# A change to a kernel

A Trainium2 kernel in Tile for eight cores. Each change is traced through the code before it is run; then its result is given, and at the end why.

## The inputs

From the reference program:

~~~python
kernel_name = 'mk_adaln_ffn_d1_seqx_r8_3f3190'
~~~

The reference program's inputs, by name, type and shape, before any split over the cores:

~~~text
x: bfloat16 [8, 256, 128]
cond_8: bfloat16 [8, 8]
L0_cond_skill_gate: bfloat16 [8, 128, 512]
L0_cond_skill_up: bfloat16 [8, 128, 512]
L0_cond_skill_down: bfloat16 [8, 512, 128]
L0_cond_shared_gate: bfloat16 [128, 512]
L0_cond_shared_up: bfloat16 [128, 512]
L0_cond_shared_down: bfloat16 [512, 128]
L0_ffn_shared_w1: bfloat16 [256, 128]
L0_ffn_shared_w2: bfloat16 [128, 256]
L0_ffn_expert_w1: bfloat16 [8, 256, 128]
L0_ffn_expert_w2: bfloat16 [8, 128, 256]
L0_ffn_router_w: bfloat16 [8, 128]
L0_ffn_ln_gamma: bfloat16 [128]
L0_ffn_ln_beta: bfloat16 [128]
~~~

## The kernel

This version passes the check below.

~~~python
from concourse import bass, mybir
from concourse.libnrt import ArmIdentity
from concourse.masks import make_identity
from concourse.kernels.custom_comms.operand import get_peer_info
BF = mybir.dt.bfloat16
F32 = mybir.dt.float32
U32 = mybir.dt.uint32
ACT = mybir.ActivationFunctionType
ALU = mybir.AluOpType
AX = mybir.AxisListType
ENG = mybir.EngineType
CORES = ("core_a", "core_b", "hbm")
def input_shard_spec():
    return {
        "x": (CORES, None, None),
        "cond_8": (CORES, None),
        "L0_ffn_expert_w1": (CORES, None, None),
        "L0_ffn_expert_w2": (CORES, None, None),
        "L0_ffn_shared_w1": (CORES, None),
        "L0_ffn_shared_w2": (CORES, None),
    }
def kernel(tc, ins, outs):
    nc = tc.nc
    ins = {k: v[:] for k, v in ins.items()}
    out = outs[0][:]
    PE, V, S, G, SP = nc.tensor, nc.vector, nc.scalar, nc.gpsimd, nc.sync
    skill = [ins["L0_cond_skill_" + n] for n in ("gate", "up", "down")]
    shared = [ins["L0_cond_shared_" + n] for n in ("gate", "up", "down")]
    arms = {}
    for k in range(128):
        a = ArmIdentity(k, n=128)
        arms[a.logical] = a
    with (
        tc.sbuf_pool(name="c", bufs=1) as cp,
        tc.sbuf_pool(name="w", bufs=4) as wp,
        tc.psum_pool(name="ps", bufs=2) as ps,
        tc.psum_pool(name="pa", bufs=1) as pa,
    ):
        wall = cp.tile([128, 8, 512], BF, name="wall")
        wall2 = cp.tile([128, 8, 64], BF, name="wall2")
        wloc = cp.tile([128, 512], BF, name="wloc")
        wloc2 = cp.tile([128, 64], BF, name="wloc2")
        osb = [cp.tile([128, 128], BF, name=f"osb{t}") for t in range(2)]
        gath = [cp.tile([32, 8, 4, 128], BF, name=f"gath{t}") for t in range(2)]
        own = cp.tile([32, 2, 4, 128], BF, name="own")
        lg = cp.tile([128, 8], BF, name="lg")
        x_sb = cp.tile([128, 256], BF, name="x_sb")
        raw = cp.tile([128, 768], BF, name="raw")
        mw = [[cp.tile([128, 512], BF, name=f"m{m}{n}") for n in "gud"] for m in range(3)]
        rw = cp.tile([128, 128], BF, name="rw")
        gam = cp.tile([128, 128], BF, name="gam")
        bet = cp.tile([128, 128], BF, name="bet")
        one = cp.tile([128, 128], BF, name="one")
        sm = cp.tile([128, 4], F32, name="sm")
        ident = cp.tile([128, 128], BF, name="ident")
        ident2 = cp.tile([128, 128], BF, name="ident2")
        iota = cp.tile([128, 8], U32, name="iota")
        mhalf = cp.tile([128, 1], F32, name="mhalf")
        warm = cp.tile([128, 1], F32, name="warm")
        qa = cp.tile([128, 768], BF, name="qa")
        qb = cp.tile([128, 768], BF, name="qb")
        wz = cp.tile([128, 512], BF, name="wz")
        cn = cp.tile([128, 4], F32, name="cn")
        sel = cp.tile([128, 6, 128], BF, name="sel")
        with tc.manual_schedule(engines={ENG.PE, ENG.DVE, ENG.Activation, ENG.Pool, ENG.SP}):
            make_identity(nc, ident[:])
            G.iota(iota[:], [[1, 8]], base=0, channel_multiplier=0)
            G.memset(mhalf[:], -0.5)
            G.dma_start(out=raw[0:32, 512:640], in_=ins["L0_ffn_shared_w1"])
            G.dma_start(out=raw[32:48, 512:768], in_=ins["L0_ffn_shared_w2"])
            SP.dma_start(out=lg[:], in_=ins["cond_8"].broadcast_to([128, 8]))
            SP.dma_start(out=x_sb[:], in_=ins["x"][0].rearrange("(p t) d -> p (t d)", t=2))
            SP.dma_start(out=raw[:, 0:256], in_=ins["L0_ffn_expert_w1"][0].rearrange("(p j) d -> p (j d)", j=2))
            SP.dma_start(out=mw[2][0][:], in_=shared[0])
            SP.dma_start(out=raw[:, 256:512], in_=ins["L0_ffn_expert_w2"][0])
            SP.dma_start(out=mw[2][1][:], in_=shared[1])
            V.memset(warm[:], 0.0)
            V.memset(wz[:].bitcast(U32), 0)
            V.memset(raw[0:32, 640:768], 0.0)
            V.memset(cn[:, 0:1], 0.5 / 256)
            V.memset(cn[:, 1:2], -0.5 / 256)
            V.memset(cn[0:32, 0:1], 0.5 / 128)
            V.memset(cn[0:32, 1:2], -0.5 / 128)
            V.memset(sm[:], 0.0)
            V.memset(one[:], 1.0)
            V.memset(sel[:].bitcast(U32), 0)
            V.memset(bet[:].bitcast(U32), 0)
            V.memset(rw[:].bitcast(U32), 0)
            V.memset(qa[:, 512:768].bitcast(U32), 0)
            V.memset(qb[:, 512:768].bitcast(U32), 0)
            cctx = tc.collective(
                replica_groups=[list(range(8))], shared_outs=[wall[:], wall2[:], gath[0][:], gath[1][:]], sems=4
            )
            with cctx as cc:
                s_w, s_w2, s_o = cc.sems[0], cc.sems[1], cc.sems[2:]
                S.activation(warm[:], warm[:], ACT.Gelu_apprx_tanh)
                mx = cp.tile([128, 8], BF, name="mx")
                ix = cp.tile([128, 8], U32, name="ix")
                df = cp.tile([128, 1], F32, name="df")
                th = cp.tile([128, 1], F32, name="th")
                wt = cp.tile([128, 2], F32, name="wt")
                V.max(out=mx[:], in_=lg[:])
                V.max_index(out=ix[:], in_max=mx[:], in_values=lg[:])
                V.tensor_tensor(out=df[:], in0=mx[:, 0:1], in1=mx[:, 1:2], op=ALU.subtract)
                def skill_src(n, v):
                    src = skill[n][bass.ds(v, 1)]
                    return (
                        src.rearrange("o h i -> (o h) i") if n < 2
                        else src.rearrange("o (p c) h -> (o p) (c h)", c=4)
                    )
                for e, eng in ((0, SP), (1, G)):
                    v = eng.value_load(ix[0:1, e : e + 1], min_val=0, max_val=7)
                    for n in range(3):
                        if e == 0 and n == 2:
                            SP.dma_start(out=rw[0:8, :], in_=ins["L0_ffn_router_w"])
                            SP.dma_start(out=bet[0:1, :], in_=ins["L0_ffn_ln_beta"].unsqueeze(0))
                            SP.dma_start(out=mw[2][2][:], in_=shared[2].rearrange("(p c) h -> p (c h)", c=4))
                        eng.dma_start(out=mw[e][n][:], in_=skill_src(n, v))
                SP.dma_start(out=gam[:], in_=ins["L0_ffn_ln_gamma"].unsqueeze(0).broadcast_to([128, 128]))
                wps = pa.tile([128, 512], F32, name="wps", tag="f")
                def spin(n, cols=512):
                    for _ in range(n):
                        PE.matmul(wps[:, :cols], lhsT=wz[:, 0:128], rhs=wz[:, :cols], start=True, stop=True)
                spin(5)
                xT = cp.tile([128, 256], BF, name="xT")
                ptx = pa.tile([128, 2, 128], BF, name="ptx", tag="pt")
                for t in range(2):
                    PE.transpose(ptx[:, t, :], x_sb[:, t * 128 : (t + 1) * 128], ident[:])
                hp = cp.tile([128, 4], F32, name="hp")
                hn = cp.tile([128, 4], F32, name="hn")
                junk = cp.tile([128, 256], BF, name="junk")
                def q_half(lo, hi, c):
                    V.tensor_scalar(hp[:, lo:hi], sm[:, lo:hi], c, 0.5e-5, ALU.mult, ALU.max)
                    V.tensor_scalar(hn[:, lo:hi], sm[:, lo:hi], -c, -0.5e-5, ALU.mult, ALU.min)
                def q_cmp(i, neg, W=V):
                    lo, hi = ((0, 128), (128, 256), (256, 512), (512, 768))[i]
                    P = 48 if i == 3 else 128
                    q, h, op = ((qa, hp, ALU.is_gt), (qb, hn, ALU.is_lt))[neg]
                    W.tensor_scalar(q[:P, lo:hi], raw[:P, lo:hi], h[:P, i : i + 1], h[:P, i : i + 1], op, ALU.mult)
                def q_mm(out_ap, sl, r0=0, r1=128):
                    for k, q in enumerate((qa, qb)):
                        PE.matmul(out_ap, lhsT=q[:, sl], rhs=ident2[:, r0:r1], start=(k == 0), stop=(k == 1))
                y = {}
                hids = {}
                gps, ups, gas, ubs = {}, {}, {}, {}
                def mm_g(m, t):
                    gps[m, t] = gp = ps.tile([128, 4, 128], F32, name="gp", tag="g")
                    for c in range(4):
                        PE.matmul(
                            gp[:, c, :], lhsT=mw[m][0][:, c:512:4], rhs=xT[:, t * 128 : (t + 1) * 128], start=True, stop=True
                        )
                def mm_u(m, t):
                    ups[m, t] = up = (ps if t or m == 2 else pa).tile(
                        [128, 4, 128], F32, name="up", tag="u" if t or m == 2 else ("y1", "f")[m]
                    )
                    for c in range(4):
                        PE.matmul(
                            up[:, c, :], lhsT=mw[m][1][:, c:512:4], rhs=xT[:, t * 128 : (t + 1) * 128], start=True, stop=True
                        )
                def gelu(m, t):
                    gas[m, t] = ga = wp.tile([128, 512], BF, name="ga", bufs=6)
                    S.activation(ga[:], gps[m, t][:].rearrange("p a b -> p (a b)"), ACT.Gelu_apprx_tanh)
                def ucopy(m, t):
                    ubs[m, t] = ub = wp.tile([128, 512], BF, name="ub", bufs=1)
                    S.activation(ub[:], ups[m, t][:].rearrange("p a b -> p (a b)"), ACT.Copy, scale=wt[:, m : m + 1])
                def mul(m, t, part=None):
                    if part in (None, 0):
                        hids[m, t] = wp.tile([128, 512], BF, name="hid", bufs=6)
                    c = slice(0, 512) if part is None else slice(part * 256, part * 256 + 256)
                    hv = hids[m, t][:, c]
                    u = ups[m, t][:].rearrange("p a b -> p (a b)")[:, c]
                    if (m, t) in ubs:
                        V.tensor_tensor(out=hv, in0=gas[m, t][:, c], in1=ubs[m, t][:, c], op=ALU.mult)
                    elif m == 2:
                        V.tensor_tensor(out=hv, in0=gas[m, t][:, c], in1=u, op=ALU.mult)
                    else:
                        V.scalar_tensor_tensor(hv, gas[m, t][:, c], wt[:, m : m + 1], u, ALU.mult, ALU.mult)
                def down(m, t, cs=(0, 1, 2, 3)):
                    if t not in y:
                        y[t] = pa.tile([128, 128], F32, name=f"y{t}", tag=f"y{t}")
                    for c in cs:
                        k = slice(c * 128, (c + 1) * 128)
                        PE.matmul(
                            y[t][:], lhsT=hids[m, t][:, k], rhs=mw[m][2][:, k],
                            start=(m == 2 and c == 0), stop=(m == 1 and c == 3),
                        )
                V.tensor_scalar(ident2[:], ident[:], 2.0, None, ALU.mult)
                V.tensor_reduce(
                    sm[:, 0:2], raw[:, 0:256].rearrange("p (j d) -> p j d", j=2), AX.X, ALU.add,
                    apply_absolute_value=True,
                )
                for t in range(2):
                    S.copy(
                        xT[:, t * 128 : (t + 1) * 128].rearrange("d (f e q) -> d e q f", f=2, e=2),
                        ptx[:, :, t * 64 : (t + 1) * 64].rearrange("d e (q f) -> d e q f", f=2),
                    )
                S.activation(junk[:48, :], raw[:48, 512:768], ACT.Abs, accum_out=sm[:48, 3:4])
                S.activation(junk[:], raw[:, 256:512], ACT.Abs, accum_out=sm[:, 2:3])
                S.activation(th[:], df[:], ACT.Tanh, scale=0.5)
                q_half(0, 2, 0.5 / 128)
                q_cmp(0, 0)
                q_cmp(0, 1)
                q_cmp(1, 0)
                q_cmp(1, 1)
                q_half(2, 3, 0.5 / 256)
                mm_g(2, 0)
                gelu(2, 0)
                mm_g(2, 1)
                gelu(2, 1)
                mm_u(2, 0)
                mm_u(2, 1)
                q_cmp(2, 1)
                q_cmp(2, 0)
                pq = pa.tile([128, 2, 128], F32, name="pq", tag="pt")
                hq = (hp, ALU.mult, 0.5e-5, ALU.max), (hn, ALU.mult, -0.5e-5, ALU.min)
                for k, (h, op0, lim, op1) in enumerate(hq):
                    G.tensor_scalar(h[:, 3:4], sm[:, 3:4], cn[:, k : k + 1], lim, op0, op1)
                q_cmp(3, 0, G)
                for j in range(2):
                    q_mm(pq[:, j, :], slice(j * 128, (j + 1) * 128))
                S.copy(wloc[:, 0:256], pq[:].rearrange("p a b -> p (a b)"))
                V.tensor_scalar(wt[:, 0:1], th[:], 0.5, 0.5, ALU.mult, ALU.add)
                mul(2, 0)
                mul(2, 1)
                V.tensor_scalar(wt[:, 1:2], th[:], -0.5, 0.5, ALU.mult, ALU.add)
                mm_g(0, 0)
                gelu(0, 0)
                pqb = pa.tile([128, 2, 128], F32, name="pqb", tag="y0")
                for j in range(2):
                    q_mm(pqb[:, j, :], slice(256 + j, 512, 2))
                mm_u(0, 0)
                S.copy(wloc[:, 256:512], pqb[:].rearrange("p a b -> p (a b)"))
                inc = cc.remote_dma_broadcast_einops(wall[:], wloc[:], remote_sem=s_w, repeat="R p f -> S p R f")
                q_cmp(3, 1, G)
                mm_g(1, 0)
                gelu(1, 0)
                mul(0, 0)
                mm_u(1, 0)
                mul(1, 0)
                mm_g(0, 1)
                gelu(0, 1)
                mm_u(0, 1)
                mul(0, 1)
                mm_g(1, 1)
                gelu(1, 1)
                mm_u(1, 1)
                rwp = pa.tile([128, 72], F32, name="rwp", tag="pt")
                PE.matmul(rwp[:, 64:72], lhsT=rw[:], rhs=ident[:, 0:8], start=True, stop=True)
                down(2, 0)
                down(0, 0)
                down(1, 0)
                rwT = cp.tile([128, 8], BF, name="rwT")
                S.copy(rwT[:], rwp[:, 64:72])
                ucopy(1, 1)
                q_mm(rwp[:, 0:48], slice(512, 640), 0, 48)
                q_mm(rwp[:, 48:64], slice(640, 768), 32, 48)
                down(2, 1)
                down(0, 1)
                st = cp.tile([128, 2, 6], F32, name="st")
                mv = cp.tile([128, 2, 2], F32, name="mv")
                ve = cp.tile([128, 2], F32, name="ve")
                rs = cp.tile([128, 2], F32, name="rs")
                cen = cp.tile([128, 2, 128], BF, name="cen")
                dg = cp.tile([128, 2, 128], BF, name="dg")
                hT = [cp.tile([128, 128], BF, name=f"hT{t}") for t in range(2)]
                gm = cp.tile([128, 2], F32, name="gm")
                oh = cp.tile([128, 2, 8], U32, name="oh")
                dgt = cp.tile([128, 2, 128], BF, name="dgt")
                def ln_stats(t):
                    V.bn_stats(st[:, t, :], y[t][:])
                    V.bn_aggr(mv[:, t, :], st[:, t, :])
                def ln_pow(t):
                    V.tensor_scalar(ve[:, t : t + 1], mv[:, t, 1:2], 1e-5, None, ALU.add)
                    G.tensor_tensor(out=rs[:, t : t + 1], in0=ve[:, t : t + 1], in1=mhalf[:], op=ALU.pow)
                def ln_cen(t):
                    V.scalar_tensor_tensor(cen[:, t, :], y[t][:], mv[:, t, 0:1], gam[:], ALU.subtract, ALU.mult)
                def ln_diag(t):
                    V.tensor_scalar(dg[:, t, :], ident[:], rs[:, t : t + 1], None, ALU.mult)
                pth = {}
                def ln_beta(t):
                    pth[t] = pa.tile([128, 128], F32, name=f"pth{t}", tag=("pt", "y1")[t])
                    PE.matmul(pth[t][:], lhsT=bet[:], rhs=one[:], start=True, stop=False)
                def ln_out(t):
                    p = pth[t]
                    PE.matmul(p[:], lhsT=cen[:, t, :], rhs=dg[:, t, :], start=False, stop=True)
                    (S.copy if t == 0 else V.tensor_copy)(hT[t][:], p[:])
                def router(t):
                    lp = pa.tile([128, 8], F32, name=f"lp{t}", tag="pt")[:]
                    m8, d8, t8, n8, e8 = (cp.tile([128, 8], F32, name=f"{n}{t}") for n in ("m8", "d8", "t8", "n8", "e8"))
                    i8 = cp.tile([128, 8], U32, name=f"i8{t}")
                    ss = cp.tile([128, 2], F32, name=f"ss{t}")
                    PE.matmul(lp, lhsT=hT[t][:], rhs=rwT[:], start=True, stop=True)
                    yield
                    V.max(out=m8[:], in_=lp)
                    yield
                    V.max_index(out=i8[:], in_max=m8[:], in_values=lp)
                    yield
                    V.tensor_tensor(out=d8[:], in0=lp, in1=m8[:, 0:1].broadcast_to([128, 8]), op=ALU.subtract)
                    S.activation(t8[:], d8[:], ACT.Tanh, scale=0.5)
                    yield
                    V.tensor_tensor(out=oh[:, t, :], in0=iota[:], in1=i8[:, 0:1].broadcast_to([128, 8]), op=ALU.is_equal)
                    yield
                    V.tensor_scalar(n8[:], t8[:], -1.0, 1.0, ALU.mult, ALU.add)
                    yield
                    V.reciprocal(n8[:], n8[:])
                    yield
                    V.scalar_tensor_tensor(e8[:], t8[:], 1.0, n8[:], ALU.add, ALU.mult, accum_out=ss[:, 0:1])
                    yield
                    V.reciprocal(gm[:, t : t + 1], ss[:, 0:1])
                    yield
                    G.tensor_scalar(dgt[:, t, :], ident[:], gm[:, t : t + 1], None, ALU.mult)
                    yield
                sv, ops = {}, {}
                zi = [0]
                def w1_of(e, j):
                    if e == 8:
                        return wsh[:, j * 128 : (j + 1) * 128]
                    return wall[:, e, j * 128 : (j + 1) * 128]
                def w2_of(e, j):
                    if e == 8:
                        return wall2[:, :, 32 + 16 * j : 48 + 16 * j]
                    return wall[:, e, 256 + j * 128 : 384 + j * 128]
                def zbank():
                    n = zi[0]
                    zi[0] += 1
                    return (pa if n % 3 == 2 else ps).tile([128, 2, 2, 128], F32, name="zp", tag=("g", "g", "y0")[n % 3])
                def ffn1(t, *es, split=False):
                    zp = zbank()
                    for k, e in enumerate(es):
                        for j in range(2):
                            PE.matmul(zp[:, k, j, :], lhsT=w1_of(e, j), rhs=hT[t][:], start=True, stop=True)
                    silu([(t, e) for e in es], zp, split)
                def shared1():
                    zp = zbank()
                    for t in range(2):
                        for j in range(2):
                            PE.matmul(zp[:, t, j, :], lhsT=w1_of(8, j), rhs=hT[t][:], start=True, stop=True)
                    silu([(0, 8), (1, 8)], zp)
                def silu(keys, zp, split=False):
                    s = wp.tile([128, 2, 2, 128], BF, name="s", bufs=10)
                    n = len(keys)
                    for c in [slice(k, k + 1) for k in range(n)] if split else [slice(0, n)]:
                        S.activation(s[:, c].rearrange("p a b c -> p (a b c)"), zp[:, c].rearrange("p a b c -> p (a b c)"), ACT.Silu)
                    for k, key in enumerate(keys):
                        sv[key] = s[:, k]
                fin = {}
                oi = [0]
                def fin_start(t):
                    fin[t] = pa.tile([128, 128], F32, name=f"fin{t}", tag=("f", "pt")[t])
                    PE.matmul(fin[t][:], lhsT=xT[:, t * 128 : (t + 1) * 128], rhs=ident[:], start=True, stop=False)
                def ffn2(t, *es):
                    n = oi[0]
                    oi[0] += 1
                    op = (pa if n % 3 == 2 else ps).tile([128, 2, 128], F32, name="op", tag=("u", "u", "y1")[n % 3])
                    for k, e in enumerate(es):
                        for j in range(2):
                            PE.matmul(op[:, k, :], lhsT=sv[t, e][:, j, :], rhs=w2_of(e, j), start=(j == 0), stop=(j == 1))
                    ops[t, es[0]] = op
                def pick(t, *es, at=0):
                    n = len(es)
                    V.copy_predicated(
                        sel[:, at : at + n], oh[:, t, es[0] : es[0] + n].unsqueeze(2).broadcast_to([128, n, 128]),
                        ops[t, es[0]][:, 0:n],
                    )
                def shared2(t):
                    for j in range(2):
                        PE.matmul(fin[t][:], lhsT=sv[t, 8][:, j, :], rhs=w2_of(8, j), start=False, stop=False)
                def finish(t):
                    acc = (4, 5, 2, 3) if t else (0, 1)
                    for k in acc:
                        PE.matmul(fin[t][:], lhsT=dgt[:, t, :], rhs=sel[:, k, :], start=False, stop=k == acc[-1])
                    S.copy(osb[t][:], fin[t][:])
                S.copy(wloc2[:], rwp[:, 0:64])
                S.activation(warm[:], warm[:], ACT.Silu)
                ln_beta(0)
                ln_stats(0)
                ln_pow(0)
                inc2 = cc.remote_dma_broadcast_einops(wall2[:], wloc2[:], remote_sem=s_w2, repeat="R p f -> S p R f")
                ln_cen(0)
                mul(1, 1)
                wps = ps.tile([128, 512], F32, name="wps2", tag="g")
                spin(2)
                down(1, 1)
                ln_diag(0)
                ln_out(0)
                ln_stats(1)
                ln_pow(1)
                cc.wait_inc(s_w, inc, acquire=[wall[:]])
                r0, r1 = router(0), router(1)
                def step(r, n=1):
                    for _ in range(n):
                        next(r)
                step(r0)
                ffn1(0, 0)
                step(r0)
                ln_cen(1)
                ffn1(0, 1, 2)
                step(r0, 3)
                ln_diag(1)
                ffn1(0, 3, 4)
                step(r0)
                ffn1(0, 5, 6)
                ln_beta(1)
                ln_out(1)
                step(r0)
                ffn2(0, 0)
                fin_start(0)
                pick(0, 0)
                step(r0)
                ffn1(0, 7)
                ffn2(0, 1, 2)
                step(r1, 2)
                pick(0, 1, 2)
                cc.wait_inc(s_w2, inc2, acquire=[wall2[:]])
                wsh = cp.tile([128, 256], BF, name="wsh")
                G.tensor_copy(wsh[:].rearrange("p (r i) -> p r i", r=8), wall2[:, :, 0:32])
                ffn1(1, 0, 1)
                step(r1, 2)
                step(r0)
                ffn2(0, 3, 4)
                pick(0, 3, 4)
                step(r0)
                ffn1(1, 2, 3)
                step(r1, 2)
                ffn2(0, 5, 6)
                pick(0, 5, 6)
                step(r1)
                shared1()
                ffn2(0, 7)
                pick(0, 7, at=1)
                step(r1)
                ffn1(1, 4, 5)
                ffn2(1, 0, 1)
                pick(1, 0, 1, at=2)
                step(r1, 2)
                ffn1(1, 6, 7, split=True)
                shared2(0)
                ffn2(1, 2, 3)
                finish(0)
                pick(1, 2, 3, at=2)
                fin_start(1)
                ffn2(1, 4, 5)
                pick(1, 4, 5, at=4)
                shared2(1)
                ffn2(1, 6)
                pick(1, 6, at=2)
                ffn2(1, 7)
                pick(1, 7, at=3)
                finish(1)
                for arm in tc.SwitchCoreId([ENG.Pool, ENG.SP, ENG.DVE, ENG.Activation]):
                    me = arm.logical % 8
                    root = arms[arm.logical - me]
                    peer = get_peer_info(arm.pa, root.pa)
                    mask = peer.peer_dma_mask
                    for t in range(2):
                        if me:
                            cc.remote_dma_fused([
                                bass.RemoteDMATransfer(
                                    pieces=[
                                        (
                                            [bass.Src(osb[t][b * 32 : b * 32 + 32, :])],
                                            [bass.Dst(
                                                gath[t][:, me, b, :], rid=peer.peer_routing_id, pnc=peer.peer_pid,
                                                write_sem=s_o[t].sem,
                                            )],
                                        )
                                        for b in range(4)
                                    ],
                                    dma_engine_mask=mask, alu_op=0,
                                )
                            ])
                        else:
                            dst = out.rearrange("r (t q b) d -> t q r (b d)", t=2, b=4)[t]
                            src = gath[t][:].rearrange("q r b d -> q r (b d)")
                            for b in range(4):
                                V.tensor_copy(own[:, t, b, :], osb[t][b * 32 : b * 32 + 32, :])
                            if t:
                                S.dma_start(
                                    out=out[0].rearrange("(t q b) d -> q t (b d)", t=2, b=4),
                                    in_=own[:].rearrange("q t b d -> q t (b d)"),
                                )
                            cc.wait_inc(s_o[t], 3 * 16 + 4 * 8, acquire=[gath[t][:]])
                            SP.dma_start(out=dst[:, 1:], in_=src[:, 1:])
~~~

## The check

Each version is built for the chip and then run in the instruction-level simulator with its race detector on. The run must end, and the outputs must be finite and agree with the reference within bounds. A version can fail by a data race, a semaphore race, a deadlock, NaN or inf, wrong values, a read of memory that it has not written, or a refusal by the build. The simulator fills memory that was never written with NaN and refuses most reads of bytes that still belong to an earlier tile. Tile gives a tile its slot at its first write; tiles of one tag take their slots in the order in which the code first writes them, while other ready work may be reordered; a deadlock over slots is found when the kernel is built. The race detector takes semaphore waits and drains, with what follows from them, as order. Queue order serves between TensorE's matmuls and transposes, except in the row-tile case below; on another engine it does not order a compute instruction's write after an earlier compute instruction's read, whatever the distance. It also counts as data races, when nothing orders them, two engines on one PSUM bank and 32-partition quadrant, reads included; two matmuls from different row tiles of one tiling mode into one bank and quadrant; and two Pool instructions in which different Q7 cores both read or both write the same 16 partitions, the cores being counted from each operand's start partition. A wait on an engine's compute instruction covers its earlier compute instructions. Most reads of SBUF or PSUM bytes last written under another tensor's name are refused, padding included.

## Change 1, to the kernel above

~~~diff
--- before.py
+++ after.py
@@ -189,6 +189,9 @@
                     sm[:, 0:2], raw[:, 0:256].rearrange("p (j d) -> p j d", j=2), AX.X, ALU.add,
                     apply_absolute_value=True,
                 )
+                S.activation(th[:], df[:], ACT.Tanh, scale=0.5)
+                S.activation(wt[:, 0:1], th[:], ACT.Copy, bias=0.5, scale=0.5)
+                S.activation(wt[:, 1:2], th[:], ACT.Copy, bias=0.5, scale=-0.5)
                 for t in range(2):
                     S.copy(
                         xT[:, t * 128 : (t + 1) * 128].rearrange("d (f e q) -> d e q f", f=2, e=2),
@@ -196,7 +199,6 @@
                     )
                 S.activation(junk[:48, :], raw[:48, 512:768], ACT.Abs, accum_out=sm[:48, 3:4])
                 S.activation(junk[:], raw[:, 256:512], ACT.Abs, accum_out=sm[:, 2:3])
-                S.activation(th[:], df[:], ACT.Tanh, scale=0.5)
                 q_half(0, 2, 0.5 / 128)
                 q_cmp(0, 0)
                 q_cmp(0, 1)
@@ -219,10 +221,7 @@
                 for j in range(2):
                     q_mm(pq[:, j, :], slice(j * 128, (j + 1) * 128))
                 S.copy(wloc[:, 0:256], pq[:].rearrange("p a b -> p (a b)"))
-                V.tensor_scalar(wt[:, 0:1], th[:], 0.5, 0.5, ALU.mult, ALU.add)
                 mul(2, 0)
-                mul(2, 1)
-                V.tensor_scalar(wt[:, 1:2], th[:], -0.5, 0.5, ALU.mult, ALU.add)
                 mm_g(0, 0)
                 gelu(0, 0)
                 pqb = pa.tile([128, 2, 128], F32, name="pqb", tag="y0")
@@ -234,19 +233,20 @@
                 q_cmp(3, 1, G)
                 mm_g(1, 0)
                 gelu(1, 0)
+                mul(2, 1)
                 mul(0, 0)
+                mm_g(0, 1)
+                gelu(0, 1)
                 mm_u(1, 0)
                 mul(1, 0)
-                mm_g(0, 1)
-                gelu(0, 1)
                 mm_u(0, 1)
                 mul(0, 1)
+                down(2, 0)
                 mm_g(1, 1)
                 gelu(1, 1)
                 mm_u(1, 1)
                 rwp = pa.tile([128, 72], F32, name="rwp", tag="pt")
                 PE.matmul(rwp[:, 64:72], lhsT=rw[:], rhs=ident[:, 0:8], start=True, stop=True)
-                down(2, 0)
                 down(0, 0)
                 down(1, 0)
                 rwT = cp.tile([128, 8], BF, name="rwT")
@@ -324,30 +324,19 @@
                     n = zi[0]
                     zi[0] += 1
                     return (pa if n % 3 == 2 else ps).tile([128, 2, 2, 128], F32, name="zp", tag=("g", "g", "y0")[n % 3])
-                def ffn1(t, *es, split=False):
+                def ffn1(t, *es):
                     zp = zbank()
                     for k, e in enumerate(es):
                         for j in range(2):
                             PE.matmul(zp[:, k, j, :], lhsT=w1_of(e, j), rhs=hT[t][:], start=True, stop=True)
-                    silu([(t, e) for e in es], zp, split)
-                def shared1():
-                    zp = zbank()
-                    for t in range(2):
-                        for j in range(2):
-                            PE.matmul(zp[:, t, j, :], lhsT=w1_of(8, j), rhs=hT[t][:], start=True, stop=True)
-                    silu([(0, 8), (1, 8)], zp)
-                def silu(keys, zp, split=False):
+                    silu([(t, e) for e in es], zp)
+                def silu(keys, zp):
                     s = wp.tile([128, 2, 2, 128], BF, name="s", bufs=10)
-                    n = len(keys)
-                    for c in [slice(k, k + 1) for k in range(n)] if split else [slice(0, n)]:
-                        S.activation(s[:, c].rearrange("p a b c -> p (a b c)"), zp[:, c].rearrange("p a b c -> p (a b c)"), ACT.Silu)
+                    c = slice(0, len(keys))
+                    S.activation(s[:, c].rearrange("p a b c -> p (a b c)"), zp[:, c].rearrange("p a b c -> p (a b c)"), ACT.Silu)
                     for k, key in enumerate(keys):
                         sv[key] = s[:, k]
-                fin = {}
                 oi = [0]
-                def fin_start(t):
-                    fin[t] = pa.tile([128, 128], F32, name=f"fin{t}", tag=("f", "pt")[t])
-                    PE.matmul(fin[t][:], lhsT=xT[:, t * 128 : (t + 1) * 128], rhs=ident[:], start=True, stop=False)
                 def ffn2(t, *es):
                     n = oi[0]
                     oi[0] += 1
@@ -366,10 +355,14 @@
                     for j in range(2):
                         PE.matmul(fin[t][:], lhsT=sv[t, 8][:, j, :], rhs=w2_of(8, j), start=False, stop=False)
                 def finish(t):
-                    acc = (4, 5, 2, 3) if t else (0, 1)
+                    acc = (2, 3, 4, 5) if t else (0, 1)
                     for k in acc:
                         PE.matmul(fin[t][:], lhsT=dgt[:, t, :], rhs=sel[:, k, :], start=False, stop=k == acc[-1])
                     S.copy(osb[t][:], fin[t][:])
+                fin = {}
+                def fin_start(t):
+                    fin[t] = pa.tile([128, 128], F32, name=f"fin{t}", tag=("f", "pt")[t])
+                    PE.matmul(fin[t][:], lhsT=xT[:, t * 128 : (t + 1) * 128], rhs=ident[:], start=True, stop=False)
                 S.copy(wloc2[:], rwp[:, 0:64])
                 S.activation(warm[:], warm[:], ACT.Silu)
                 ln_beta(0)
@@ -379,6 +372,7 @@
                 ln_cen(0)
                 mul(1, 1)
                 wps = ps.tile([128, 512], F32, name="wps2", tag="g")
+                fin_start(0)
                 spin(2)
                 down(1, 1)
                 ln_diag(0)
@@ -404,48 +398,46 @@
                 ln_out(1)
                 step(r0)
                 ffn2(0, 0)
-                fin_start(0)
                 pick(0, 0)
                 step(r0)
-                ffn1(0, 7)
+                cc.wait_inc(s_w2, inc2, acquire=[wall2[:]])
+                wsh = cp.tile([128, 256], BF, name="wsh")
+                G.tensor_copy(wsh[:].rearrange("p (r i) -> p r i", r=8), wall2[:, :, 0:32])
+                ffn1(0, 7, 8)
                 ffn2(0, 1, 2)
                 step(r1, 2)
                 pick(0, 1, 2)
-                cc.wait_inc(s_w2, inc2, acquire=[wall2[:]])
-                wsh = cp.tile([128, 256], BF, name="wsh")
-                G.tensor_copy(wsh[:].rearrange("p (r i) -> p r i", r=8), wall2[:, :, 0:32])
                 ffn1(1, 0, 1)
                 step(r1, 2)
                 step(r0)
                 ffn2(0, 3, 4)
+                ffn1(1, 2, 3)
                 pick(0, 3, 4)
                 step(r0)
-                ffn1(1, 2, 3)
-                step(r1, 2)
+                step(r1)
+                ffn1(1, 4, 5)
                 ffn2(0, 5, 6)
                 pick(0, 5, 6)
                 step(r1)
-                shared1()
                 ffn2(0, 7)
                 pick(0, 7, at=1)
                 step(r1)
-                ffn1(1, 4, 5)
+                ffn1(1, 6, 7)
                 ffn2(1, 0, 1)
                 pick(1, 0, 1, at=2)
-                step(r1, 2)
-                ffn1(1, 6, 7, split=True)
+                step(r1)
+                ffn1(1, 8)
                 shared2(0)
                 ffn2(1, 2, 3)
+                pick(1, 2, 3, at=4)
+                step(r1, 2)
+                ffn2(1, 4, 5)
+                pick(1, 4, 5, at=2)
                 finish(0)
-                pick(1, 2, 3, at=2)
                 fin_start(1)
-                ffn2(1, 4, 5)
-                pick(1, 4, 5, at=4)
+                ffn2(1, 6, 7)
+                pick(1, 6, 7, at=4)
                 shared2(1)
-                ffn2(1, 6)
-                pick(1, 6, at=2)
-                ffn2(1, 7)
-                pick(1, 7, at=3)
                 finish(1)
                 for arm in tc.SwitchCoreId([ENG.Pool, ENG.SP, ENG.DVE, ENG.Activation]):
                     me = arm.logical % 8
~~~

### Trace

1. Hunks in order.
 - Tanh into `th` moves ahead of the two `xT` copies, and two ScalarE Copy activations now write `wt[:, 0:1]` and `wt[:, 1:2]`.
 - The old Tanh line goes.
 - The two VectorE writes of `wt` go, and `mul(2, 1)` leaves its place.
 - `mul(2, 1)` reappears before `mul(0, 0)`; `mm_g(0, 1)`/`gelu(0, 1)` move before `mm_u(1, 0)`; `down(2, 0)` moves before `mm_g(1, 1)` (tags g, u, f, y0).
 - `shared1` and `split` go; `silu` writes one slice `slice(0, len(keys))`.
 - `fin_start` is defined later; the order of `acc` changes.
 - `fin_start(0)` moves before `spin(2)` (tag f).
 - The tail: the `s_w2` wait and `wsh` come earlier; `ffn1(0, 7, 8)` and `ffn1(1, 8)` replace `shared1`; the picks get new `at` values; the steps of `r1` are spread differently.

2. `S.activation(wt[:, 0:1], th[:], ACT.Copy, bias=0.5, scale=0.5)`: is it legal and equal in value? The Trainium skill's ScalarE page gives `func(scale * in + bias)` with scale and bias as immediates or pointers, so the results are 0.5·th+0.5 and −0.5·th+0.5, those of the removed `tensor_scalar` lines. Operands are fp32 in SBUF, [128,1]. `th` is written one line earlier on the same engine, and `df` by VectorE much earlier. Tile records both dependencies.

3. Who reads `wt` first? `mul(0, 0)` on VectorE through `wt[:, m : m + 1]`, then `mul(1, 0)`, then `ucopy(1, 1)` on ScalarE. All stand after both writes in the code. Could the early Tanh block ScalarE in a cycle? It waits for `df`, which needs only `lg`, a DMA. `df` needs neither `ptx` nor `sm`. No loop.

4. Tag g (2 slots). The order of first writes is gp(2,0), gp(2,1), gp(0,0), gp(1,0), gp(0,1), gp(1,1), wps2. gp(0,1) takes the slot of gp(0,0), which `gelu(0, 0)` has freed earlier in ScalarE's order. gp(1,1) takes the slot of gp(1,0), freed by `gelu(1, 0)`. `ga` makes six tiles for six buffers.

5. Tag u: up(2,0), up(2,1), up(0,1), up(1,1). `mm_u(0, 1)` needs `mul(2, 0)`, which precedes it. `mm_u(1, 1)` needs the moved `mul(2, 1)`: that stands before `mul(0, 0)` on VectorE and needs only gelu(2,1) and `mm_u(2, 1)`, both early. Closed by `mul(2, 1)` directly above `mul(0, 0)`.

6. `down(2, 0)` first writes `y[0]` on tag y0, held before by `pqb`. Its reader `S.copy(wloc[:, 256:512], ...)` is ahead of `gelu(1, 0)` on ScalarE. Its inputs, hid(2,0) and `mw[2][2]`, come from earlier instructions. The flags remain start at m==2, c==0 and stop at m==1, c==3. The matmuls now between write other tiles, and no two live tiles share a bank, so the has_written bits of y0 are not cleared.

7. `fin_start(0)` on tag f: the earlier holders are wps (`spin(5)`) and up(1,0), last read by `mul(1, 0)`. That VectorE instruction lies long before. Does anything else write f until `finish(0)`? `wps2` carries tag g, and no zp or op uses f. The group stays open over many matmuls in other banks, and the PSUM page limits a first_mm clear to the bank of its output. `xT` and `ident` are ready. The accumulation survives. The name `fin` is bound before the call.

8. zbank numbers by hand: (0;0) 0 g, (0;1,2) 1 g, (0;3,4) 2 y0, (0;5,6) 3 g, (0;7,8) 4 g, (1;0,1) 5 y0, (1;2,3) 6 g, (1;4,5) 7 g, (1;6,7) 8 y0, (1;8) 9 g. Ten `s` tiles meet `bufs=10`. Trip 4 waits for silu 1, trip 6 for silu 3, trip 8 for silu 5, trip 9 for silu 6; each precedes in ScalarE's order. Trip 2 takes y0 after `ln_cen(0)` has read `y[0]`. In trip 9 only index 0 is written and only `slice(0, 1)` is read, so nothing unwritten is touched.

9. `wsh`: is it written before `ffn1(0, 7, 8)`? The wait on `s_w2`, the tile and `G.tensor_copy(wsh...)` are the three lines before it. `wall2[:, :, 0:32]` gives 8×32 = 256 columns. The sends of `wloc2` happen before any core reaches this wait and need no peer's result, so no cross-core cycle forms. Pool's dgt0 and dgt1 come after the copy; its earlier `pow` does not depend on it.

10. ffn2 numbers: (0;0) u, (0;1,2) u, (0;3,4) y1, (0;5,6) u, (0;7) u, (1;0,1) y1, (1;2,3) u, (1;4,5) u, (1;6,7) y1. Number 2 needs `pth1` freed: `ln_out(1)` copies it earlier. Number 5 needs `pick(0, 3, 4)`, 6 needs `pick(0, 5, 6)`, 7 needs `pick(0, 7)`, 8 needs `pick(1, 0, 1)`. Each pick precedes its consumer in the code, so the slots cannot lock.

11. Router steps. r0: 1, 2, 3–5, 6, 7, 8, 9, 10, the last after `pick(0, 3, 4)`. `oh[0]` comes at step 5, before `pick(0, 0)`. r1: 1–2, 3–4, 5, 6, 7, 8, 9–10. `oh[1]` at step 5 stands before `pick(1, 0, 1)`; `dgt[1]` at step 10 stands before `finish(1)`. Ten yields each, so no StopIteration. Tag pt goes lp0, lp1, fin1: lp0 is last read at r0 step 4, before r1 begins; lp1 is last read at r1 step 4, before `fin_start(1)`.

12. `sel` contents. For t=0 slots 0 and 1 get experts 0–7. For t=1 experts 0,1 and 4,5 go to slots 2,3 and experts 2,3 and 6,7 to slots 4,5. One expert is chosen per row, so at most one slot is nonzero, and `acc = (2, 3, 4, 5)` sums all four. The stop falls on slot 5. `finish(0)` reads only slots 0 and 1, which no t=1 pick writes.

13. Shared expert: `shared2(0)` reads `sv[0, 8]`, index 1 of trip 4, and `shared2(1)` reads `sv[1, 8]`, index 0 of trip 9. Both are set before their calls and after `fin_start` of their half. `w2_of(8, j)` reads `wall2` after the moved wait.

14. Weighing: no fault was found. The riskiest new access is the matmul on `wsh` in `ffn1(0, 7, 8)`, closed by the `G.tensor_copy` and the `s_w2` wait above it. Some doubt is left over how the builder takes an immediate bias on Copy, which the printed lines do not show. The forecast is a pass.

Verdict before the run: it passes the check (chance of passing: 87 in 100).

### Result

The version passed the check.

## Why change 1 passed

A near version read memory that it had not written, or went out of bounds:

~~~text
concourse.bass_interp.WorkerFailure: Worker process crashed during simulation: 1 (exit code 1), 2 (exit code 1), 3 (exit code 1), 4 (exit code 1), 5 (exit code 1), 6 (exit code 1), 7 (exit code 1), 8 (exit code 1)
Worker 1 raised RuntimeError: Attempt to read data for sbuf tensor dgt_385 (id: 74) accessed memory that's uninitialized
(The other workers' errors are in this exception's `raised`, and on stderr.)
~~~

From that version to this one:

~~~diff
--- before.py
+++ after.py
@@ -431,5 +431,5 @@
                 ffn2(1, 2, 3)
                 pick(1, 2, 3, at=4)
-                step(r1)
+                step(r1, 2)
                 ffn2(1, 4, 5)
                 pick(1, 4, 5, at=2)
~~~

The place where this version could most easily have broken is the hand-driven router generator. `router(t)` has ten `yield`s, and only its tenth stretch writes `dgt[:, t, :]`, through `G.tensor_scalar(dgt[:, t, :], ...)`. `finish(1)` multiplies by that half, so `r1` needs ten steps before it.

The new tail gives `r1` 2, 2, 1, 1, 1, 1 and then `step(r1, 2)`: ten. That last line follows `pick(1, 2, 3, at=4)`, ahead of `finish(1)`. `r0` also gets ten.

The near version differs only in `step(r1)` at that place, so `r1` stops after nine: `gm[:, 1:2]` is written and `dgt[:, 1, :]` never is. Its message names exactly that tile: "Attempt to read data for sbuf tensor dgt_385 ... accessed memory that's uninitialized". The reading instruction is not named; it is likely the first matmul of `finish(1)`, since `finish(0)` uses the half that `r0` wrote.

The rule comes from the check: never-written memory is NaN, and a version can fail by a read of it. The ten-step need comes from the code. Tile cannot supply an instruction that a generator never emitted.

The trace in hindsight. Step 11 decided it: its list of `r1` steps ends in "9–10", and it places `dgt[1]` before `finish(1)`. Step 14 ranks `wsh` as the riskiest access, whereas the near run broke on `dgt`.

Step 3's list of the readers of `wt` is incomplete: `mul(0, 1)` also reads `wt[:, 0:1]`, between `mul(1, 0)` and `ucopy(1, 1)`. It too stands after both writes, so the conclusion holds.

Step 9 is false in "before any core reaches this wait": `cc.wait_inc` executes nothing here; it makes this core's later accesses to `wall2` wait for the count.

Step 13 is false in "Both are set before their calls and after `fin_start` of their half": `ffn1(1, 8)` sets `sv[1, 8]` before `fin_start(1)`; it is `shared2(1)` that follows it.

The slot numbers in steps 4, 8 and 10 recount correctly. The pass settles, for build and simulator, the doubt about an immediate bias on Copy; a chip was not run.

To carry over. When a change redistributes the steps of a generator that emits instructions, add up its steps before each consumer and compare them with its yields: one step short leaves the last stretch's output unwritten (here the half `dgt[:, 1, :]`), and in the near version only the simulated read noticed.
